# A change to a kernel

A Trainium2 kernel in Tile. Each change is traced through the code before it is run; then its result is given, and at the end why.

## The inputs

From the reference program:

~~~python
kernel_name = 'mk_adj_resnorm_d2_adj_512_2768ad'
def setup_inputs(seed: int = 0):
    np.random.seed(seed)
    _w = jnp.asarray
    def _rec_inputs():
        import jax
        import jax.numpy as jnp
        _gk = jax.random.key(seed)
        x = -0.0003929 + 0.9999 * jax.random.normal(jax.random.fold_in(_gk, 1), (128, 128, 512), jnp.float32)
        _a = jax.random.bernoulli(jax.random.fold_in(_gk, 2), 0.0625, (128, 128, 128))
        _a = jnp.logical_or(_a, jnp.swapaxes(_a, -1, -2))
        _a = jnp.logical_or(_a, jnp.eye(128, dtype=bool))
        _af = _a.astype(jnp.float32)
        _af = _af * jax.random.uniform(jax.random.fold_in(_gk, 3), (128, 128, 128), jnp.float32, 0.05, 1)
        adj = _af
        return x, adj
    x, adj = _rec_inputs()
    def _L0_gnn_setup():
        import jax, jax.numpy as jnp
        import numpy as np
        EPS = 1e-06
        key = jax.random.key(seed)
        k1, k2, k3 = jax.random.split(key, 3)
        B, N, F, O = (8, 4096, 512, 512)
        x = jax.random.normal(k1, (B, N, F), dtype=jnp.float32)
        adj = jax.random.uniform(k2, (B, N, N), dtype=jnp.float32)
        W = jax.random.normal(k3, (O, 2 * F), dtype=jnp.float32) * (1.0 / np.sqrt(2 * F))
        return {'x': x, 'adj': adj, 'W': W}
    _L0_gnn_all = _L0_gnn_setup()
    _L0_gnn_in = {k: v for k, v in _L0_gnn_all.items() if k in ('W', )}
    del _L0_gnn_all
    def _L1_gnn_setup():
        import jax, jax.numpy as jnp
        import numpy as np
        B, N, F_IN, F_HID, F_OUT = (32, 1024, 512, 512, 512)
        def _gcn_layer(x, adj, W, b):
            support = jnp.einsum('bnf,fh->bnh', x, W)
            return jnp.einsum('bnm,bmh->bnh', adj, support) + b
        key = jax.random.key(seed)
        ks = jax.random.split(key, 8)
        def xavier(k, fan_in, fan_out):
            bound = float(np.sqrt(6.0 / (fan_in + fan_out)))
            return jax.random.uniform(k, (fan_in, fan_out), jnp.float32, -bound, bound)
        return {'batch_graph': jax.random.normal(ks[0], (B, N, F_IN), jnp.float32), 'adj': jax.random.uniform(ks[1], (B, N, N), jnp.float32), 'W1': xavier(ks[2], F_IN, F_HID), 'b1': jnp.zeros((F_HID,), jnp.float32), 'W2': xavier(ks[3], F_HID, F_HID), 'b2': jnp.zeros((F_HID,), jnp.float32), 'W3': xavier(ks[4], F_HID, F_OUT), 'b3': jnp.zeros((F_OUT,), jnp.float32)}
    _L1_gnn_all = _L1_gnn_setup()
    _L1_gnn_in = {k: v for k, v in _L1_gnn_all.items() if k in ('W1', 'b1', 'W2', 'b2', 'W3', 'b3', )}
    del _L1_gnn_all
    return {
        "x": x,
        "adj": adj,
        "L0_gnn_W": _L0_gnn_in["W"],
        "L1_gnn_W1": _L1_gnn_in["W1"],
        "L1_gnn_b1": _L1_gnn_in["b1"],
        "L1_gnn_W2": _L1_gnn_in["W2"],
        "L1_gnn_b2": _L1_gnn_in["b2"],
        "L1_gnn_W3": _L1_gnn_in["W3"],
        "L1_gnn_b3": _L1_gnn_in["b3"],
    }
~~~

## The kernel

This version passes the check below.

~~~python
from contextlib import ExitStack
import concourse.bass as bass
import concourse.tile as tile
from concourse import mybir
from concourse._compat import with_exitstack
F32 = mybir.dt.float32
AF = mybir.ActivationFunctionType
OP = mybir.AluOpType
AX = mybir.AxisListType
P = 128
G = 4
DEG_EPS = 1e-6
LN_EPS = 1e-5
@with_exitstack
def gnn_resnorm_kernel(
    ctx: ExitStack,
    tc: tile.TileContext,
    x: bass.AP,
    xT: bass.AP,
    adj: bass.AP,
    adjT: bass.AP,
    w0T: bass.AP,
    w1: bass.AP,
    b1: bass.AP,
    w2: bass.AP,
    b2: bass.AP,
    w3: bass.AP,
    b3: bass.AP,
    out: bass.AP,
):
    nc = tc.nc
    NG, _, _, F = x.shape
    C = F // P
    H = F // 2
    assert F == 512 and x.shape[1] == P and x.shape[2] == G
    consts = ctx.enter_context(tc.tile_pool(name="consts", bufs=1))
    loads = ctx.enter_context(tc.tile_pool(name="loads", bufs=2))
    work = ctx.enter_context(tc.tile_pool(name="work", bufs=1))
    small = ctx.enter_context(tc.tile_pool(name="small", bufs=4))
    dram = ctx.enter_context(tc.tile_pool(name="dram", bufs=4, space=bass.MemoryType.DRAM))
    psum = ctx.enter_context(tc.tile_pool(name="psum", bufs=8, space=bass.MemoryType.PSUM))
    X, XT, AT, AR, AH, R = {}, {}, {}, {}, {}, {}
    XA, Y, U, G1, GA, H1, HA, S2, H2, KA, S3, OUT = ({} for _ in range(12))
    CHAIN = {}
    def pinned(ins):
        return tc.keep_in_program_order(ins)
    def add(dst, a, b, op=OP.add, engine=None):
        return (engine or nc.vector).tensor_tensor(dst, a, b, op=op)
    def weight(w, name):
        t = consts.tile([P, C, F], F32, tag=name, name=name)
        nc.sync.dma_start(t, w.rearrange("(c p) o -> p c o", p=P))
        return t
    def weight_blocks(w, name):
        b00, b01 = w[:, 0:2, 0:H], w[:, 0:2, H:F]
        b10, b11 = w[:, 2:4, 0:H], w[:, 2:4, H:F]
        t = consts.tile([P, 3, 2, H], F32, tag=f"{name}_t", name=f"{name}_t")
        t2, t3, t4 = (t[:, i] for i in range(3))
        add(t3, b11, b01, OP.subtract)
        add(b01, b01, b00, OP.subtract)
        add(t2, b11, b01, OP.subtract)
        add(t4, b10, t2, OP.subtract)
        return {1: b00, 2: b10, 3: b11, 4: t4, 5: b01, 6: t2, 7: t3}
    def data_blocks(t, name, pin=False):
        a00, a01 = t[:, 0:2, 0:2, :], t[:, 2:4, 0:2, :]
        a10, a11 = t[:, 0:2, 2:4, :], t[:, 2:4, 2:4, :]
        s = work.tile([P, 3, 2, 2, P], F32, tag="xs" if pin else "as", name=f"{name}_s", bufs=1 if pin else 2)
        s1, s2, s4 = (s[:, i] for i in range(3))
        for dst, a, b, op in (
            (s1, a10, a11, OP.add),
            (s2, s1, a00, OP.subtract),
            (a10, a00, a10, OP.subtract),
            (s4, a01, s2, OP.subtract),
        ):
            ins = add(dst, a, b, op, nc.gpsimd)
            if pin:
                pinned(ins)
        return {1: a00, 2: a01, 3: s4, 4: a11, 5: s1, 6: s2, 7: a10}
    def bias_cols(b, name):
        t = consts.tile([P, C], F32, tag=name, name=name)
        nc.sync.dma_start(t, b.rearrange("(c p) -> p c", p=P))
        return t
    def load(q):
        XT[q] = loads.tile([P, C, G, P], F32, tag="xT", name=f"xT_{q}")
        pinned(nc.sync.dma_start(XT[q], xT[q]))
        AR[q] = loads.tile([P, G, P], F32, tag="ar", name=f"ar_{q}")
        pinned(nc.sync.dma_start(AR[q], adj[q]))
        AT[q] = loads.tile([P, G, P], F32, tag="at", name=f"at_{q}", bufs=3)
        pinned(nc.sync.dma_start(AT[q], adjT[q]))
    def load_rows(q):
        X[q] = loads.tile([P, G, F], F32, tag="x", name=f"x_{q}", bufs=1)
        pinned(nc.sync.dma_start(X[q], x[q]))
    def degrees(q):
        d = small.tile([P, G], F32, tag="deg", name=f"deg_{q}")
        pinned(nc.vector.tensor_reduce(d, AR[q], axis=AX.X, op=OP.add))
        pinned(nc.vector.tensor_scalar(d, d, DEG_EPS, None, op0=OP.max))
        pinned(nc.vector.reciprocal(d, d))
        dd = dram.tile([G, P], F32, tag="dd", name=f"dd_{q}")
        pinned(nc.sync.dma_start(dd.rearrange("g i -> i g"), d))
        R[q] = loads.tile([P, G, P], F32, tag="r", name=f"r_{q}", bufs=1)
        pinned(
            nc.sync.dma_start(
                R[q], bass.AP(tensor=dd.tensor, offset=dd.offset, ap=[[0, P], [P, G], [1, P]])
            )
        )
    def normalized(q):
        AH[q] = loads.tile([P, G, P], F32, tag="ah", name=f"ah_{q}")
        pinned(nc.vector.tensor_tensor(AH[q], AT[q], R[q], op=OP.mult))
    neg_half = consts.tile([P, 2], F32, tag="neg_half", name="neg_half")
    nc.vector.memset(neg_half, -0.5)
    wb_raw = weight(w0T[F : 2 * F], "wb")
    load(0)
    wa_raw = weight(w0T[0:F], "wa")
    wb_sb = weight_blocks(wb_raw, "wb")
    XA[0] = data_blocks(XT[0], "x_0", pin=True)
    wa_sb = weight_blocks(wa_raw, "wa")
    degrees(0)
    load_rows(0)
    w1_raw = weight(w1, "w1")
    b1_sb = bias_cols(b1, "b1")
    w2_raw = weight(w2, "w2")
    b2_sb = bias_cols(b2, "b2")
    w3_raw = weight(w3, "w3")
    b3_sb = consts.tile([P, F], F32, tag="b3", name="b3")
    nc.sync.dma_start(b3_sb, bass.AP(tensor=b3.tensor, offset=b3.offset, ap=[[0, P], [1, F]]))
    normalized(0)
    w1_sb = weight_blocks(w1_raw, "w1")
    w2_sb = weight_blocks(w2_raw, "w2")
    w3_sb = weight_blocks(w3_raw, "w3")
    def bank(name):
        return psum.tile([P, 2, H], F32, tag="ps", name=name)
    def copied(p, name):
        t = work.tile([P, 2, H], F32, tag="s", name=name, bufs=6)
        nc.scalar.copy(t, p)
        return t
    def product(p, a, b, k, start, transposed):
        for o in range(2):
            for c in range(2):
                if transposed:
                    lhsT, rhs = b[k][:, c, o * P : (o + 1) * P], a[k][:, c].rearrange("p g n -> p (g n)")
                else:
                    lhsT, rhs = a[k][:, c, o, :], b[k][:, c, :]
                nc.tensor.matmul(
                    p[:, o, :], lhsT, rhs, start=start and o == 0 and c == 0, stop=c == 1, skip_group_check=True
                )
    def aggregate(p, q, m, n):
        for j in range(2):
            g = 2 * m + j
            nc.tensor.matmul(
                p[:, j, :], AH[q][:, g, :], Y[q][:, g, n * H : (n + 1) * H],
                start=False, stop=True, skip_group_check=True,
            )
    def wino_a(key, a, b, c00, c11, transposed=False, inner=None):
        py, pz, px = bank(f"{key}_y"), bank(f"{key}_z"), bank(f"{key}_x")
        product(py, a, b, 1, True, transposed)
        s1 = copied(py, f"{key}_s1")
        product(pz, a, b, 5, True, transposed)
        product(py, a, b, 6, False, transposed)
        s2 = copied(py, f"{key}_s2")
        product(px, a, b, 2, True, transposed)
        if inner is not None:
            add(s2, s2, pz)
            inner(px, 0, 0)
        c00(s1, px)
        product(py, a, b, 7, False, transposed)
        s3 = copied(py, f"{key}_s3")
        if inner is None:
            c11(s3, pz)
        CHAIN[key] = py, pz, s2, s3
    def wino_b(key, a, b, c10, c01, c11=None, transposed=False, inner=None):
        py, pz, s2, s3 = CHAIN.pop(key)
        if inner is not None:
            inner(pz, 1, 1)
            c11(s3, pz)
        product(py, a, b, 4, False, transposed)
        if inner is not None:
            inner(py, 1, 0)
        c10(py)
        if inner is not None:
            pv = bank(f"{key}_v")
            product(pv, a, b, 3, True, transposed)
            inner(pv, 0, 1)
            c01(s2, pv)
        else:
            product(pz, a, b, 3, False, transposed)
            c01(s2, pz)
    def rows(t, m, n):
        return t[:, 2 * m : 2 * m + 2, n * H : (n + 1) * H]
    def cols(t, m, n):
        return t[:, 2 * n : 2 * n + 2, 2 * m : 2 * m + 2, :]
    def sums_to(t, m, n):
        return lambda s, p: add(rows(t, m, n), p, s)
    def layernorm(t, gs, name, store=None):
        k = len(gs)
        mv = small.tile([P, k, 2], F32, tag="mv", name=f"mv_{name}")
        for i, g in enumerate(gs):
            st = small.tile([P, 6], F32, tag="st", name=f"st_{name}_{i}")
            nc.vector.bn_stats(st, t[:, g, :])
            nc.vector.bn_aggr(mv[:, i, :], st)
        rstd = small.tile([P, 2, k], F32, tag="rstd", name=f"rstd_{name}")
        nc.gpsimd.tensor_scalar(rstd[:, 0, :], mv[:, :, 1], LN_EPS, None, op0=OP.add)
        nc.gpsimd.tensor_tensor(rstd[:, 1, :], rstd[:, 0, :], neg_half[:, 0:k], op=OP.pow)
        for i, g in enumerate(gs):
            nc.vector.tensor_scalar(
                t[:, g, :], t[:, g, :], mv[:, i, 0:1], rstd[:, 1, i : i + 1], op0=OP.subtract, op1=OP.mult
            )
    def seg_y_a(q):
        Y[q] = work.tile([P, G, F], F32, tag="row", name=f"y_{q}", bufs=2)
        wino_a(f"y_{q}", XA[q], wb_sb, sums_to(Y[q], 0, 0), sums_to(Y[q], 1, 1))
    def seg_y_b(q):
        wino_b(
            f"y_{q}", XA[q], wb_sb, lambda p: nc.scalar.copy(rows(Y[q], 1, 0), p), sums_to(Y[q], 0, 1)
        )
    def residual(q, m, n):
        def f(s, p):
            u = rows(U[q], m, n)
            add(u, p, s)
            nc.vector.scalar_tensor_tensor(u, u, 0.0, rows(X[q], m, n), op0=OP.max, op1=OP.add)
        return f
    def seg_l0_a(q):
        U[q] = work.tile([P, G, F], F32, tag="u", name=f"u_{q}", bufs=2)
        wino_a(
            f"l0_{q}", XA[q], wa_sb, residual(q, 0, 0), None,
            inner=lambda p, m, n: aggregate(p, q, m, n),
        )
    def seg_l0_b(q):
        wino_b(
            f"l0_{q}", XA[q], wa_sb,
            lambda p: nc.vector.scalar_tensor_tensor(
                rows(U[q], 1, 0), p, 0.0, rows(X[q], 1, 0), op0=OP.max, op1=OP.add
            ),
            residual(q, 0, 1),
            residual(q, 1, 1),
            inner=lambda p, m, n: aggregate(p, q, m, n),
        )
        for m in range(2):
            layernorm(U[q], (2 * m, 2 * m + 1), f"0_{q}_{m}")
    def seg_g1(q, gs):
        if gs[0] == 0:
            G1[q] = work.tile([P, C, G, P], F32, tag="T", name=f"g1_{q}", bufs=2)
        for g in gs:
            p = bank(f"g1_{q}_{g}").rearrange("p a (b n) -> p (a b) n", n=P)
            for c in range(C):
                nc.tensor.matmul(p[:, c, :], U[q][:, g, c * P : (c + 1) * P], AT[q][:, g, :], start=True, stop=True)
            nc.scalar.copy(G1[q][:, :, g, :], p)
        if gs[-1] == G - 1:
            GA[q] = data_blocks(G1[q], f"g1_{q}")
    def with_b3(q):
        for g in range(G):
            pinned(add(U[q][:, g, :], U[q][:, g, :], b3_sb, OP.add, nc.gpsimd))
    def relu_cols(q, c, m0, m1):
        t = H1[q][:, c, 2 * m0 : 2 * m1, :]
        nc.scalar.activation(t, t, AF.Relu, bias=b1_sb[:, c : c + 1])
    def sums_cols(q, m, n):
        def f(s, p):
            add(cols(H1[q], m, n), p.rearrange("p o (g n) -> p o g n", n=P), s.rearrange("p o (g n) -> p o g n", n=P))
            if (m, n) == (0, 0):
                relu_cols(q, 0, 0, 1)
                relu_cols(q, 1, 0, 1)
            if (m, n) == (0, 1):
                relu_cols(q, 2, 0, 2)
                relu_cols(q, 3, 0, 2)
        return f
    def seg_h1_a(q):
        H1[q] = work.tile([P, C, G, P], F32, tag="T", name=f"h1_{q}", bufs=2)
        wino_a(f"h1_{q}", GA[q], w1_sb, sums_cols(q, 0, 0), sums_cols(q, 1, 1), transposed=True)
    def seg_h1_b(q):
        def c10(p):
            for o in range(2):
                nc.scalar.activation(
                    H1[q][:, o, 2:4, :], p[:, o, :].rearrange("p (g n) -> p g n", n=P), AF.Relu, bias=b1_sb[:, o : o + 1]
                )
        wino_b(f"h1_{q}", GA[q], w1_sb, c10, sums_cols(q, 0, 1), transposed=True)
        HA[q] = data_blocks(H1[q], f"h1_{q}")
    def seg_s2_a(q):
        S2[q] = work.tile([P, G, F], F32, tag="row", name=f"s2_{q}", bufs=2)
        wino_a(f"s2_{q}", HA[q], w2_sb, sums_to(S2[q], 0, 0), sums_to(S2[q], 1, 1))
    def seg_s2_b(q):
        wino_b(
            f"s2_{q}", HA[q], w2_sb, lambda p: nc.scalar.copy(rows(S2[q], 1, 0), p), sums_to(S2[q], 0, 1)
        )
    def seg_h2(q):
        H2[q] = work.tile([P, C, G, P], F32, tag="T", name=f"h2_{q}", bufs=2)
        for o in range(C):
            p = bank(f"h2_{q}_{o}").rearrange("p a (b n) -> p (a b) n", n=P)
            for g in range(G):
                nc.tensor.matmul(p[:, g, :], S2[q][:, g, o * P : (o + 1) * P], AT[q][:, g, :], start=True, stop=True)
            nc.scalar.activation(H2[q][:, o], p, AF.Relu, bias=b2_sb[:, o : o + 1])
        KA[q] = data_blocks(H2[q], f"h2_{q}")
    def seg_s3_a(q):
        S3[q] = work.tile([P, G, F], F32, tag="row", name=f"s3_{q}", bufs=2)
        wino_a(f"s3_{q}", KA[q], w3_sb, sums_to(S3[q], 0, 0), sums_to(S3[q], 1, 1))
    def seg_s3_b(q):
        wino_b(
            f"s3_{q}", KA[q], w3_sb, lambda p: nc.scalar.copy(rows(S3[q], 1, 0), p), sums_to(S3[q], 0, 1)
        )
    def seg_last(q, gs):
        o = work.tile([P, 2, F], F32, tag="o", name=f"o_{q}_{gs[0]}", bufs=3)
        for i, g in enumerate(gs):
            p = bank(f"o_{q}_{g}").rearrange("p a n -> p (a n)")
            nc.tensor.matmul(p, AT[q][:, g, :], S3[q][:, g, :], start=True, stop=True)
            nc.vector.tensor_tensor(o[:, i, :], p, U[q][:, g, :], op=OP.add)
        layernorm(o, (0, 1), f"1_{q}_{gs[0]}")
        nc.sync.dma_start(out[q][:, gs[0] : gs[0] + 2, :], o)
    for t in range(NG + 1):
        new, old, more = t < NG, t >= 1, t + 1 < NG
        if more:
            load(t + 1)
        if new:
            seg_y_a(t)
        if old:
            seg_s2_a(t - 1)
            with_b3(t - 1)
        if new:
            seg_y_b(t)
        if old:
            seg_s2_b(t - 1)
        if new:
            seg_l0_a(t)
        if old:
            seg_h2(t - 1)
        if new:
            seg_l0_b(t)
        if old:
            seg_s3_a(t - 1)
        if more:
            load_rows(t + 1)
            degrees(t + 1)
        if new:
            seg_g1(t, (0, 1))
        if old:
            seg_s3_b(t - 1)
        if new:
            seg_g1(t, (2, 3))
        if old:
            seg_last(t - 1, (0, 1))
        if new:
            seg_h1_a(t)
        if old:
            seg_last(t - 1, (2, 3))
        if more:
            XA[t + 1] = data_blocks(XT[t + 1], f"x_{t + 1}", pin=True)
            normalized(t + 1)
        if new:
            seg_h1_b(t)
def kernel(**inputs):
    import numpy as np
    import concourse.bacc as bacc
    from concourse.bass_utils import run_bass_kernel_spmd
    def host(name, axes=None):
        a = np.asarray(inputs[name])
        return np.ascontiguousarray(a if axes is None else a.transpose(axes))
    B, N, F = 128, 128, 512
    NG, C = B // G, F // P
    x = np.asarray(inputs["x"]).reshape(NG, G, N, F)
    adj = np.asarray(inputs["adj"]).reshape(NG, G, N, N)
    arrays = {
        "in_x_dram": np.ascontiguousarray(x.transpose(0, 2, 1, 3)),
        "in_xT_dram": np.ascontiguousarray(x.reshape(NG, G, N, C, P).transpose(0, 4, 3, 1, 2)),
        "in_adj_dram": np.ascontiguousarray(adj.transpose(0, 2, 1, 3)),
        "in_adjT_dram": np.ascontiguousarray(adj.transpose(0, 3, 1, 2)),
        "in_w0T_dram": host("L0_gnn_W", (1, 0)),
        "in_w1_dram": host("L1_gnn_W1"),
        "in_b1_dram": host("L1_gnn_b1"),
        "in_w2_dram": host("L1_gnn_W2"),
        "in_b2_dram": host("L1_gnn_b2"),
        "in_w3_dram": host("L1_gnn_W3"),
        "in_b3_dram": host("L1_gnn_b3"),
    }
    nc = bacc.Bacc("TRN2", target_bir_lowering=False, num_devices=1)
    args = [
        nc.dram_tensor(name, a.shape, mybir.dt.from_np(a.dtype), kind="ExternalInput").ap()
        for name, a in arrays.items()
    ]
    args.append(nc.dram_tensor("out_0_dram", (NG, N, G, F), F32, kind="ExternalOutput").ap())
    with tile.TileContext(nc) as tc:
        gnn_resnorm_kernel(tc, *args)
    r = run_bass_kernel_spmd(nc, [arrays], core_ids=[0])
    out = r.results[0]["out_0_dram"]
    return np.ascontiguousarray(out.transpose(0, 2, 1, 3)).reshape(B, N, F)
~~~

## The check

Each version is built for the chip and then run in the instruction-level simulator with its race detector on. The run must end, and the outputs must be finite and agree with the reference within bounds. A version can fail by a data race, a semaphore race, a deadlock, NaN or inf, wrong values, a read of memory that it has not written, or a refusal by the build. The simulator fills memory that was never written with NaN and refuses most reads of bytes that still belong to an earlier tile. Tile gives a tile its slot at its first write; tiles of one tag take their slots in the order in which the code first writes them, while other ready work may be reordered; a deadlock over slots is found when the kernel is built. The race detector takes semaphore waits and drains, with what follows from them, as order. Queue order serves between TensorE's matmuls and transposes, except in the row-tile case below; on another engine it does not order a compute instruction's write after an earlier compute instruction's read, whatever the distance. It also counts as data races, when nothing orders them, two engines on one PSUM bank and 32-partition quadrant, reads included; two matmuls from different row tiles of one tiling mode into one bank and quadrant; and two Pool instructions in which different Q7 cores both read or both write the same 16 partitions, the cores being counted from each operand's start partition. A wait on an engine's compute instruction covers its earlier compute instructions. Most reads of SBUF or PSUM bytes last written under another tensor's name are refused, padding included.

## Change 1, to the kernel above

~~~diff
--- before.py
+++ after.py
@@ -103,7 +103,7 @@
             )
         )
     def normalized(q):
-        AH[q] = loads.tile([P, G, P], F32, tag="ah", name=f"ah_{q}")
+        AH[q] = loads.tile([P, G, P], F32, tag="ah", name=f"ah_{q}", bufs=1)
         pinned(nc.vector.tensor_tensor(AH[q], AT[q], R[q], op=OP.mult))
     neg_half = consts.tile([P, 2], F32, tag="neg_half", name="neg_half")
     nc.vector.memset(neg_half, -0.5)
@@ -122,7 +122,6 @@
     w3_raw = weight(w3, "w3")
     b3_sb = consts.tile([P, F], F32, tag="b3", name="b3")
     nc.sync.dma_start(b3_sb, bass.AP(tensor=b3.tensor, offset=b3.offset, ap=[[0, P], [1, F]]))
-    normalized(0)
     w1_sb = weight_blocks(w1_raw, "w1")
     w2_sb = weight_blocks(w2_raw, "w2")
     w3_sb = weight_blocks(w3_raw, "w3")
@@ -149,10 +148,12 @@
                 p[:, j, :], AH[q][:, g, :], Y[q][:, g, n * H : (n + 1) * H],
                 start=False, stop=True, skip_group_check=True,
             )
-    def wino_a(key, a, b, c00, c11, transposed=False, inner=None):
+    def wino_a(key, a, b, c00, c11, transposed=False, inner=None, after_s1=None):
         py, pz, px = bank(f"{key}_y"), bank(f"{key}_z"), bank(f"{key}_x")
         product(py, a, b, 1, True, transposed)
         s1 = copied(py, f"{key}_s1")
+        if after_s1 is not None:
+            after_s1()
         product(pz, a, b, 5, True, transposed)
         product(py, a, b, 6, False, transposed)
         s2 = copied(py, f"{key}_s2")
@@ -196,16 +197,20 @@
             st = small.tile([P, 6], F32, tag="st", name=f"st_{name}_{i}")
             nc.vector.bn_stats(st, t[:, g, :])
             nc.vector.bn_aggr(mv[:, i, :], st)
-        rstd = small.tile([P, 2, k], F32, tag="rstd", name=f"rstd_{name}")
+        rstd = small.tile([P, 3, k], F32, tag="rstd", name=f"rstd_{name}")
         nc.gpsimd.tensor_scalar(rstd[:, 0, :], mv[:, :, 1], LN_EPS, None, op0=OP.add)
         nc.gpsimd.tensor_tensor(rstd[:, 1, :], rstd[:, 0, :], neg_half[:, 0:k], op=OP.pow)
+        nc.gpsimd.scalar_tensor_tensor(rstd[:, 2, :], mv[:, :, 0], -1.0, rstd[:, 1, :], op0=OP.mult, op1=OP.mult)
         for i, g in enumerate(gs):
-            nc.vector.tensor_scalar(
-                t[:, g, :], t[:, g, :], mv[:, i, 0:1], rstd[:, 1, i : i + 1], op0=OP.subtract, op1=OP.mult
+            nc.scalar.activation(
+                t[:, g, :], t[:, g, :], AF.Identity, bias=rstd[:, 2, i : i + 1], scale=rstd[:, 1, i : i + 1]
             )
     def seg_y_a(q):
         Y[q] = work.tile([P, G, F], F32, tag="row", name=f"y_{q}", bufs=2)
-        wino_a(f"y_{q}", XA[q], wb_sb, sums_to(Y[q], 0, 0), sums_to(Y[q], 1, 1))
+        wino_a(
+            f"y_{q}", XA[q], wb_sb, sums_to(Y[q], 0, 0), sums_to(Y[q], 1, 1),
+            after_s1=(lambda: finish_h1(q - 1)) if q >= 1 else None,
+        )
     def seg_y_b(q):
         wino_b(
             f"y_{q}", XA[q], wb_sb, lambda p: nc.scalar.copy(rows(Y[q], 1, 0), p), sums_to(Y[q], 0, 1)
@@ -249,16 +254,16 @@
             pinned(add(U[q][:, g, :], U[q][:, g, :], b3_sb, OP.add, nc.gpsimd))
     def relu_cols(q, c, m0, m1):
         t = H1[q][:, c, 2 * m0 : 2 * m1, :]
-        nc.scalar.activation(t, t, AF.Relu, bias=b1_sb[:, c : c + 1])
+        return nc.scalar.activation(t, t, AF.Relu, bias=b1_sb[:, c : c + 1])
     def sums_cols(q, m, n):
         def f(s, p):
             add(cols(H1[q], m, n), p.rearrange("p o (g n) -> p o g n", n=P), s.rearrange("p o (g n) -> p o g n", n=P))
             if (m, n) == (0, 0):
                 relu_cols(q, 0, 0, 1)
                 relu_cols(q, 1, 0, 1)
-            if (m, n) == (0, 1):
-                relu_cols(q, 2, 0, 2)
-                relu_cols(q, 3, 0, 2)
+            if (m, n) == (1, 1):
+                relu_cols(q, 2, 1, 2)
+                relu_cols(q, 3, 1, 2)
         return f
     def seg_h1_a(q):
         H1[q] = work.tile([P, C, G, P], F32, tag="T", name=f"h1_{q}", bufs=2)
@@ -270,6 +275,9 @@
                     H1[q][:, o, 2:4, :], p[:, o, :].rearrange("p (g n) -> p g n", n=P), AF.Relu, bias=b1_sb[:, o : o + 1]
                 )
         wino_b(f"h1_{q}", GA[q], w1_sb, c10, sums_cols(q, 0, 1), transposed=True)
+    def finish_h1(q):
+        pinned(relu_cols(q, 2, 0, 1))
+        pinned(relu_cols(q, 3, 0, 1))
         HA[q] = data_blocks(H1[q], f"h1_{q}")
     def seg_s2_a(q):
         S2[q] = work.tile([P, G, F], F32, tag="row", name=f"s2_{q}", bufs=2)
@@ -307,11 +315,14 @@
             load(t + 1)
         if new:
             seg_y_a(t)
+        else:
+            finish_h1(t - 1)
         if old:
             seg_s2_a(t - 1)
             with_b3(t - 1)
         if new:
             seg_y_b(t)
+            normalized(t)
         if old:
             seg_s2_b(t - 1)
         if new:
@@ -339,7 +350,6 @@
             seg_last(t - 1, (2, 3))
         if more:
             XA[t + 1] = data_blocks(XT[t + 1], f"x_{t + 1}", pin=True)
-            normalized(t + 1)
         if new:
             seg_h1_b(t)
 def kernel(**inputs):
~~~

### Trace

1. The hunks in order.
- `normalized`: tag "ah" in pool `loads` goes from 2 slots to 1, [128,4,128] F32.
- Setup: the early `normalized(0)` call goes.
- `wino_a`: new `after_s1` hook between the copy of `py` and product 5.
- `layernorm`: `rstd` becomes [P,3,k]. A Pool `scalar_tensor_tensor` fills row 2, and ScalarE `activation` with Identity replaces the VectorE `tensor_scalar`.
- `seg_y_a`: passes `finish_h1(q - 1)` for q >= 1.
- `relu_cols` returns its instruction; the `sums_cols` relus move from (0,1) to (1,1) with a smaller range.
- `finish_h1`: two pinned relus, then `data_blocks` of `H1` (tags "T" and "as"), taken out of `seg_h1_b`.
- Main loop: `finish_h1(t - 1)` on the last trip; `normalized(t)` after `seg_y_b(t)`; the call for t+1 goes.

2. Is `AH[q]` written before its first read, and can one slot serve? On trip 0 `normalized(0)` follows `seg_y_b(0)`, and the first read is `aggregate` inside `seg_l0_a(0)`, later in the same trip. `AT[0]` and `R[0]` come from `load(0)` and `degrees(0)`, before the loop. On trip 5, `AH[5]` needs the slot of `AH[4]`, whose last reader is `inner(pv, 0, 1)` in `seg_l0_b(4)` on trip 4. That reader precedes the new write and needs nothing from it. On trip 31 the pattern is the same; on trip 32 `new` is false, so neither write nor read occurs. One slot costs overlap, not progress.

3. Does the later read of `R` collide with its single slot? `degrees(t+1)` writes `R[t+1]` on trip t after `seg_l0_b(t)`. The read of `R[t]` is now `normalized(t)` earlier on trip t, so R[t]'s reader stands ahead of the next write. The "dd" DRAM tile and the DMA order in `degrees` are unchanged. Tag "at" has 3 slots: on trip 5 `load(6)` needs the slot of `AT[3]`, last read in `seg_last(3, (2, 3))` on trip 4; `AT[4]`, `AT[5]`, `AT[6]` are then the live three. This closes.

4. Can the pinned instructions now form a cycle? The body of `keep_in_program_order` is not printed. Taking the strictest reading, one program-wide order, trip t has: `load(t+1)`, the relus of `finish_h1(t-1)`, `with_b3(t-1)`, `normalized(t)`, `load_rows(t+1)`, `degrees(t+1)`, `data_blocks` of `XT[t+1]`. Each needs only earlier code: the relus need the c01 add of `seg_h1_b(t-1)`; `with_b3(t-1)` needs the G1 reads of `U[t-1]` on trip t-1; `normalized(t)` needs `AH[t-1]` released. `load(t+1)` needs `XT[t-1]` and `AR[t-1]` released, both done by trip t-1. No edge points forward.

5. Are all four quarters of `H1` relu'd exactly once? `cols(t, m, n)` is columns 2n:2n+2, graphs 2m:2m+2.
- (0,0): columns 0 and 1, graphs 0:2, relu in its own callback.
- (1,1): `relu_cols(q, 2, 1, 2)` and column 3 cover graphs 2:4. For h1 `inner` is None, so `c11(s3, pz)` in `wino_a` calls it after its add.
- (1,0): `c10` writes columns 0 and 1, graphs 2:4, with Relu and bias.
- (0,1): the add in `seg_h1_b`, then `relu_cols(q, 2, 0, 1)` and `relu_cols(q, 3, 0, 1)` in `finish_h1`.
So once each, and `data_blocks` follows all of them.

6. Does every `HA` exist before use? Trip 0: the hook is None and `old` is false. Trip 1: `seg_y_a(1)` calls `finish_h1(0)`, then `seg_s2_a(0)` reads `HA[0]`. Trip 31: `finish_h1(30)`. Trip 32: the `else` branch runs `finish_h1(31)` before `seg_s2_a(31)`. NG is 128/4 = 32, so none is missed or doubled. The name is defined before the loop runs.

7. Slots of the moved work. Tag "T" (2) is first written H2[t-1], G1[t], H1[t], H2[t], G1[t+1]. H2[t] takes G1[t]'s slot, last read in `seg_h1_b(t)`; G1[t+1] takes H1[t]'s, last read in `seg_s2_b(t)` on trip t+1, ahead of `seg_g1(t+1)`. Tag "as" (2) keeps G1, H1, H2 order: the H1 scratch still comes before the H2 scratch on trip t+1. For PSUM, the hook sits while `py` (and only allotted names `pz`, `px`) of y is live; it takes no bank and waits for the c01 add of h1, whose banks were written earlier. At most two Winograd pairs plus a new third bank stay below 8. Tag "s" (6): y's `s1` may be held, but the hook needs no "s" tile. No cycle here.

8. The new layernorm arithmetic. Row 0 is var+eps, row 1 its power -0.5, row 2 is (mean * -1) * row 1. Identity(scale*t + bias) gives (t - mean)*rstd. The ScalarE engine computes func(scale*in+bias) in fp32, and the Trainium skill's ScalarE page allows [128,1] pointers for both; `rstd[:, 2, i : i + 1]` and `rstd[:, 1, i : i + 1]` are [128,1]. Row 2 is written by Pool before the activation reads it, across engines, which Tile orders. Any table switch for Identity is a non-issue, as cheap functions sit in every set.

9. Is the Pool op legal? All operands are SBUF F32, [128,2], starting at partition 0, so each Q7 core works on its own 16 partitions and neither shares reads nor writes with another core. The skill's GPSIMD page bars only PSUM here, and none is used; it does not list `scalar_tensor_tensor` as a Pool operation either way. That residue remains open. `rstd` grows from 16 to 24 bytes per partition, while "ah" drops 2 KiB, so space shrinks.

10. In-place users of `U`: `bn_stats` on VectorE reads, the ScalarE activation rewrites, `seg_g1` matmuls read, `with_b3` on Pool adds, `seg_last` reads. All are tracked accesses on one tile. For `o`, the output DMA follows the activations and tag "o" frees afterwards.

11. Weighing: no fault was followed to a failure. The riskiest new access is the single-slot `AH[t]` write against the previous trip's `aggregate` reads; it closes because `normalized(t)` comes after `seg_l0_b(t-1)` and before `seg_l0_a(t)`. The remaining doubt is build acceptance of the Pool instruction. The forecast is a pass.

Verdict before the run: it passes the check (chance of passing: 87 in 100).

### Result

The version was refused by the build.

~~~text
ValueError: I-251: Engine Pool is invalid for TensorScalarPtr instruction. Must be DVE. A scalar_tensor_tensor runs only on the Vector engine (DVE), and the compiler refuses the program. Use nc.vector.scalar_tensor_tensor
  line 386, in kernel: gnn_resnorm_kernel(tc, *args)
  line 333, in gnn_resnorm_kernel: seg_l0_b(t)
  line 241, in seg_l0_b: layernorm(U[q], (2 * m, 2 * m + 1), f"0_{q}_{m}")
  line 203, in layernorm: nc.gpsimd.scalar_tensor_tensor(rstd[:, 2, :], mv[:, :, 0], -1.0, rstd[:, 1, :], op0=OP.mult, op1=OP.mult)
~~~

## Trying a fix

The message names Engine Pool as invalid for the TensorScalarPtr instruction built by `nc.gpsimd.scalar_tensor_tensor` and demands DVE. The operands are not the complaint. The call is line 203 in `layernorm`, a line that change 1 added to form row 2 of `rstd`, minus mean times row 1. It is first reached from `seg_l0_b` through `U[q]`, so no schedule was reached. Step 9 left this legality open. A repair can produce the same row on an engine that has the instruction. Moving the one call to `nc.vector` keeps the arithmetic and the ScalarE normalization. Splitting it into two Pool instructions would also fit, with more edits. The other `scalar_tensor_tensor` calls already use `nc.vector`, and the remaining Pool calls are `tensor_scalar` and `tensor_tensor`, as in the passing kernel.

~~~diff
--- before.py
+++ after.py
@@ -201,5 +201,5 @@
         nc.gpsimd.tensor_scalar(rstd[:, 0, :], mv[:, :, 1], LN_EPS, None, op0=OP.add)
         nc.gpsimd.tensor_tensor(rstd[:, 1, :], rstd[:, 0, :], neg_half[:, 0:k], op=OP.pow)
-        nc.gpsimd.scalar_tensor_tensor(rstd[:, 2, :], mv[:, :, 0], -1.0, rstd[:, 1, :], op0=OP.mult, op1=OP.mult)
+        nc.vector.scalar_tensor_tensor(rstd[:, 2, :], mv[:, :, 0], -1.0, rstd[:, 1, :], op0=OP.mult, op1=OP.mult)
         for i, g in enumerate(gs):
             nc.scalar.activation(
~~~

VectorE accepts this instruction, and its inputs are SBUF F32 slices starting at partition 0. The patch adds a Pool to VectorE dependency on row 1 and a VectorE to ScalarE one on row 2, both tracked by Tile. No tile or slot count changes. The refusal came before scheduling, so a fault in the moved relus, the single "ah" slot or the Identity activation could still appear, but their orders were recounted and close. Chance of passing: 88 in 100.

The patched version passed the check.

The run confirms that the engine of this one call was the fault and that the rest of change 1 passes with it; the patched version was not run on a chip. The patch cures the fault. It gives up Pool as the engine of row 2, so VectorE takes a small instruction that waits for Pool's row 1. Two Pool instructions in the same place, as the try names them, would be another mend; no run shown tested them.

## Why change 1 failed

The engine alone decides: by the build's message, a `scalar_tensor_tensor` runs only on the Vector engine. Before the change, `layernorm` gave Pool only a `tensor_scalar` and a `tensor_tensor`, and its mean was subtracted by a VectorE `tensor_scalar`, so no such instruction stood on Pool.

On a chip. The build refuses this version, so no program exists and nothing reaches a chip.

The trace in hindsight. Step 9 went wrong. It asked "Is the Pool op legal?", checked dtype, memory and start partition, and left whether Pool takes a `scalar_tensor_tensor` as a "residue" that "remains open". Step 11 then forecast a pass over it. The opcode's engine was never settled. The printed kernel held a hint: its `scalar_tensor_tensor` uses, in `residual` and `seg_l0_b`, are on `nc.vector`, while Pool is given only `tensor_scalar` and `tensor_tensor`. That is a strong hint, though the rule itself comes from the message.

Step 8, on the arithmetic, and steps 2 and 5, on the single "ah" slot and the quarters of `H1`, hold, and the pass of the patched version agrees with them.

To carry over. When a change adds an instruction kind to an engine that did not issue it before, check that the engine accepts that kind, not only its operands; on Pool, `scalar_tensor_tensor` is refused, while the same call on `nc.vector` was accepted here.
